# A change to a kernel

A Trainium2 kernel in raw Bass. Each change is traced through the code before it is run; then its result is given, and at the end why.

## The inputs

From the reference program:

~~~python
kernel_name = 'mk_perceiver_d1_seqx_r2_e9bed4'
~~~

The reference program's inputs, by name, type and shape:

~~~text
x: float32 [4, 128, 512]
ctx_1024: float32 [4, 2048, 512]
L0_xattn_Wq: float32 [512, 1024]
L0_xattn_bq: float32 [1024]
L0_xattn_Wk: float32 [512, 1024]
L0_xattn_bk: float32 [1024]
L0_xattn_Wv: float32 [512, 1024]
L0_xattn_bv: float32 [1024]
L0_xattn_Wo: float32 [1024, 512]
L0_xattn_bo: float32 [512]
L0_attn_head_mask: float32 [16]
L0_attn_qkv_w: float32 [1536, 512]
L0_attn_qkv_b: float32 [1536]
L0_attn_fc_w: float32 [512, 512]
L0_attn_fc_b: float32 [512]
L0_ffn_sim_matrix: float32 [512, 16]
L0_ffn_gates: float32 [16]
L0_ffn_q_proj: float32 [16, 512, 128]
L0_ffn_k_proj: float32 [16, 512, 128]
L0_ffn_v_proj: float32 [16, 512, 128]
L0_ffn_o_proj: float32 [16, 128, 512]
~~~

## The kernel

This version passes the check below. Parts that the changes do not touch are left out, as marked.

~~~python
from contextlib import ExitStack
import concourse.bass as bass
from concourse import mybir
F32 = mybir.dt.float32
F32R = mybir.dt.float32r
ALU = mybir.AluOpType
ACT = mybir.ActivationFunctionType
AX = mybir.AxisListType
P = 128
BANK = 512
EPS = 1e-5
class Shapes:
    def __init__(self, x, ctx, gates):
        self.NB, self.TQ, self.D = x.shape
        self.S = ctx.shape[1]
        self.C = self.D // P
        self.E = gates.shape[0]
        self.H, self.HD = 16, 64
        self.HW = self.H * self.HD
        self.NP = self.H // 2
        self.SB = self.S // BANK
        self.NC = self.S // P
        self.HALF = self.NP // 2
LN_STEPS = ("stats_done", "mv_done", "var_done", "std_done", "rstd_done", "xn_done")
def make_identity(nc, pool, ident, sem):
    nc.gpsimd.memset(ident[:], 0.0).then_inc(sem, 1)
# ... lines 27 to 31 left out
def reach(eng, s, b, k):
    eng.wait_ge(s.sem, b * s.per + s.base + (k if s.base + k > 0 else 0))
class Count:
    def __init__(self, ctx, nc, name, per, base=1):
        self.sem, self.per, self.base = ctx.enter_context(nc.semaphore(name)), per, base
class Shared:
    def __init__(self, ctx, nc, Z):
        sb = lambda name, shape, dt=F32: ctx.enter_context(nc.sbuf_tensor(name, shape, dt))
        self.ident = sb("ident", [P, P])
        self.x2 = sb("x2", [P, Z.NB * Z.D])
        self.wv_at = nc.sbuf_base
# ... lines 43 to 50 stand in the diff
        self.rows_in = [ctx.enter_context(nc.semaphore(f"rows_in{i}")) for i in range(3)]
        self.tile_in = [ctx.enter_context(nc.semaphore(f"tile_in{i}")) for i in range(4)]
# ... lines 53 to 58 stand in the diff
        count = lambda name, per, base: Count(ctx, nc, name, per, base)
        self.ctxT = sb("ctxT", [P, 2, Z.C, Z.S], F32R)
        self.q = sb("q", [P, 2, 2, 2, P], F32R)
        self.wo = sb("wo", [P, Z.NP, Z.D])
        self.RING = 3 * Z.NC + 4
# ... lines 64 to 90 stand in the diff
    nc.scalar.copy(X.ctxT[:, 0, :, at:at + P], ps[:, bank].rearrange("p (c t) -> p c t", c=Z.C)).then_inc(X.chi_done.sem, 1)
def ctx_lo(nc, Z, X, ps, s, n, bank):
# ... lines 93 to 103 stand in the diff
        ps = ctx.enter_context(nc.psum_tensor("a_ps", [P, 8, BANK], F32))
        xs = M.x2[:].rearrange("p (b d) -> p b d", b=NB)
# ... lines 106 to 116 stand in the diff
        var, std, rstd = sb("var", [P, NB]), sb("std", [P, NB]), sb("rstd", [P, NB])
# ... lines 118 to 160 stand in the diff
            pool.dma_start(bo_b[:], bo.rearrange("(a d) -> a d", a=1).broadcast_to([P, D])).then_inc(bo_in, 16)
            make_identity(nc, pool, M.ident, id_ready)
            pool.wait_ge(bo_in, 16)
# ... lines 164 to 180 stand in the diff
            for b in range(NB):
                pe.wait_ge(ln[5], b + 1)
                if b >= 2:
                    pe.wait_ge(xT_done, b - 1)
                for c in range(C):
                    mm = nc.tensor.transpose(ps[:, XB + b % 2, c * P:(c + 1) * P], xn[:, b, c * P:(c + 1) * P], M.ident[:])
                mm.then_inc(xT_psum, 1)
# ... lines 188 to 194 stand in the diff
                for j in pairs:
                    if j == 0:
                        pe.wait_ge(xT_done, NB)
                        for c in range(C):
                            pe.wait_ge(wq_in[c], 16)
                    if j >= 2:
                        pe.wait_ge(qlo_done, j - 1)
                    for c in range(C):
# ... lines 203 to 250 stand in the diff
            layer_norm_apply(nc, dve, xs, xn, (mv, var, std, rstd), ln, NB)
            for b in range(NB):
                dve.wait_ge(xT_psum, b + 1)
                nc.vector.tensor_copy(xnT[:, :, b * P:(b + 1) * P],
                                      ps[:, XB + b % 2].rearrange("p (c t) -> p c t", c=C)).then_inc(xT_done, 1)
            dve.wait_ge(bq_in, 16)
            for units, chunks, pairs in TURNS:
                for n in chunks:
                    dve.wait_ge(X.chi_done.sem, n + 1)
# ... lines 260 to 272 stand in the diff
        ready(b)
        nc.vector.bn_stats(stats[:, b], xs[:, b]).then_inc(stats_done, 1)
    for b in range(NB):
        dve.wait_ge(stats_done, b + 1)
        nc.vector.bn_aggr(mv[:, b], stats[:, b]).then_inc(mv_done, 1)
def layer_norm_apply(nc, dve, xs, xn, tiles, sems, NB):
    mv, var, std, rstd = tiles
    _, mv_done, var_done, std_done, rstd_done, xn_done = sems
    dve.wait_ge(mv_done, NB)
    nc.vector.tensor_scalar(var[:], mv[:, :, 1], EPS, None, ALU.add).then_inc(var_done, 1)
    dve.wait_ge(std_done, 1)
    nc.vector.reciprocal(rstd[:], std[:]).then_inc(rstd_done, 1)
    dve.wait_ge(rstd_done, 1)
# ... lines 286 to 292 stand in the diff
    LAG_SCORE, LAG_EXP, LAG_WEIGH = 1, 5, 6
    LAST = STEPS + LAG_WEIGH
    ROUNDS = 2 * SB
    KB, QB, TB, OB = 0, 2, 3, 5
    issued = {t: [] for t in range(LAST + 1)}
    for c in range(NC):
        issued[c // 2].append(("v", 0, c))
        issued[HALF * SB + 3 + c // 4].append(("v", 1, c))
    chunks = iter([("ctx", s, n) for s in range(SB) for n in range(4)])
    for t, n in zip(range(STEPS - 3, LAST + 1), (3, 3, 3, 3, 2, 2)):
        issued[t] += [next(chunks) for _ in range(n)]
    issued[STEPS - 1].append(("wo", 0, 4))
    issued[STEPS + 1].append(("wo", 4, 6))
    issued[STEPS + 4].append(("wo", 6, 7))
    issued[LAST].append(("wo", 7, 8))
    ring_at = {item: at for at, item in enumerate(x for t in range(LAST + 1) for x in issued[t])}
# ... lines 309 to 314 stand in the diff
        ctxT, wk, wv, q, wo, ident = X.ctxT, M.wk, M.wv, X.q, X.wo, M.ident
        V = sb("V", [P, NC, BANK])
        kst = sb("kst", [P, 2, 2, BANK], F32R)
        prob = sb("prob", [P, 2, 2, S])
        pT = sb("pT", [P, 2, 4, P])
        attnT = sb("attnT", [P, NP, P])
        bkT = sb("bkT", [P, NP])
# ... lines 322 to 330 left out
        sem = lambda name, per: Count(ctx, nc, "b_" + name, per)
        k_psum = sem("k_psum", STEPS)
        qk_psum = sem("qk_psum", 2 * STEPS)
        t_psum = sem("t_psum", NP * ROUNDS)
        pv_done = sem("pv_done", NP * ROUNDS)
        r_psum = sem("r_psum", NP)
        khi_done = sem("khi_done", 2 * STEPS)
        exp_done = sem("exp_done", 2 * STEPS)
        te_done = sem("te_done", NP * ROUNDS // 2)
        klo_done = sem("klo_done", 2 * STEPS)
        qk_out = sem("qk_out", 2 * STEPS)
        mt_done = sem("mt_done", NP)
        negm_done = sem("negm_done", NP)
        to_done = sem("to_done", NP * ROUNDS // 2)
        total_done = sem("total_done", NP)
        rinv_done = sem("rinv_done", NP)
        rb_done = sem("rb_done", NP)
        o_free = sem("o_free", NP)
        attn_done = sem("attn_done", NP)
        bias_in = ctx.enter_context(nc.semaphore("b_bias_in"))
        ring_psum, ring_out, chi_done = X.ring_psum, X.ring_out, X.chi_done
        def start(eng, *counts):
            for s in counts:
                eng.sem_inc(s.sem, 1)
        block = ctx.enter_context(nc.Block())
        @block.sync
        def _(sp):
# ... lines 358 to 390 stand in the diff
            def v_chunk(c, bank):
                pairs = [(0, 0), (0, 1), (1, 0)]
                for m, (a, w) in enumerate(pairs):
                    for k in range(C):
                        mm = nc.tensor.matmul(ps[:, bank], ctxT[:, a, k, c * P:(c + 1) * P], wv[:, w, k],
                                              start=m == 0 and k == 0, stop=m == 2 and k == C - 1)
                mm.then_inc(ring_psum.sem, 1)
            def project(t, first, last):
# ... lines 399 to 404 left out
                if last == len(terms):
                    mm.then_inc(k_psum.sem, 1)
            def score(b, t, h):
# ... lines 408 to 414 left out
                mm.then_inc(qk_psum.sem, 1)
# ... lines 416 to 436 left out
            def spread_rinv(b, i):
                reach(pe, rinv_done, b, i + 1)
                reach(pe, pv_done, b, (i + 1) * ROUNDS)
                for h in range(2):
                    mm = nc.tensor.matmul(ps[h * HD:(h + 1) * HD, OB, P:2 * P],
                                          rinv[:, i % 2, h:h + 1].broadcast_to([P, HD]), ident[:], start=True, stop=True)
                mm.then_inc(r_psum.sem, 1)
            def ring_item(b, item):
                (kind, g, n), at = item, ring_at[item]
                bank = VB + at % 2
# ... lines 447 to 459 stand in the diff
                    reach(pe, attn_done, b, n)
                    for i in range(g, n):
                        mm = nc.tensor.matmul(ps[:, bank], attnT[:, i], wo[:, i], start=i == g, stop=i == n - 1)
                    mm.then_inc(ring_psum.sem, 1)
            start(pe, k_psum, qk_psum, t_psum, pv_done, r_psum)
            with pe.Fori(0, NB) as b:
                for t in range(LAST + 1):
                    w = t - LAG_WEIGH
                    tail = t > STEPS
                    if 0 <= w < STEPS and not tail:
                        transpose_round(b, w // SB, w % SB * 2)
                        transpose_round(b, w // SB, w % SB * 2 + 1)
                    if t < STEPS:
# ... lines 473 to 479 stand in the diff
                        score(b, t - LAG_SCORE, 0)
                    if t < STEPS:
                        project(t, 6, 3 * C)
                    if 0 <= t - LAG_SCORE < STEPS:
                        score(b, t - LAG_SCORE, 1)
                    items = list(issued[t])
                    if 0 <= w < STEPS:
                        for half in range(2):
                            weigh_round(b, w // SB, w % SB * 2 + half)
                            if t >= STEPS:
                                if w + 1 < STEPS:
                                    transpose_round(b, (w + 1) // SB, (w + 1) % SB * 2 + half)
                                for item in items[:(len(items) + 1) // 2]:
                                    ring_item(b, item)
                                items = items[(len(items) + 1) // 2:]
                        if w % SB == SB - 1:
                            spread_rinv(b, w // SB)
                    for item in items:
# ... lines 498 to 504 stand in the diff
                    w = t - LAG_WEIGH
                    if 0 <= w < STEPS:
                        n = w // SB * ROUNDS + w % SB * 2
                        reach(act, t_psum, b, n + 1)
                        reach(act, pv_done, b, n - 1)
                        nc.scalar.copy(pT[:, 0], ps[:, TB].rearrange("p (m t) -> p m t", m=4)).then_inc(te_done.sem, 1)
                    e = t - LAG_EXP
                    if 0 <= e < STEPS:
# ... lines 513 to 516 left out
                        for h in range(2):
                            p = prob[:, i % 2, h, s * BANK:(s + 1) * BANK]
                            nc.scalar.activation(p, p, ACT.Exp, bias=negm[:, i % 2, h:h + 1], scale=SCALE,
                                                 accum_out=sums[:, i % 2, h, s:s + 1]).then_inc(exp_done.sem, 1)
                    if t < STEPS:
                        reach(act, k_psum, b, t + 1)
                        reach(act, qk_psum, b, 2 * (t - 1))
                        for h in range(2):
                            rows = slice(h * HD, (h + 1) * HD)
                            nc.scalar.activation(kst[rows, t % 2, h], ps[rows, KB + t % 2], ACT.Identity,
                                                 bias=bkT[rows, t // SB:t // SB + 1]).then_inc(khi_done.sem, 1)
                    for kind, g, n in issued[t]:
                        if kind == "ctx":
# ... lines 530 to 538 stand in the diff
                    w = t - LAG_WEIGH
                    if w >= SB and w % SB == 0:
                        i = w // SB - 1
                        reach(dve, r_psum, b, i + 1)
                        if i == 0:
                            reach(dve, ring_psum, b, 0)
                        nc.vector.tensor_copy(rb[:], ps[:, OB, P:2 * P]).then_inc(rb_done.sem, 1)
                        reach(dve, rb_done, b, i + 1)
                        reach(dve, attn_done, b, i)
                        nc.vector.tensor_tensor(scaled[:], ps[:, OB, 0:P], rb[:], ALU.mult).then_inc(o_free.sem, 1)
                        reach(dve, o_free, b, i + 1)
                        nc.vector.tensor_scalar(attnT[:, i], scaled[:], bvT[:, i:i + 1], None, ALU.add).then_inc(attn_done.sem, 1)
                    if 0 <= w < STEPS:
# ... lines 552 to 554 left out
                        nc.vector.tensor_copy(pT[:, 1], ps[:, TB + 1].rearrange("p (m t) -> p m t", m=4)).then_inc(to_done.sem, 1)
                    if 0 <= w < STEPS and w % SB == SB - 1:
                        i = w // SB
                        reach(dve, exp_done, b, 2 * SB * (i + 1))
                        nc.vector.tensor_reduce(total[:], sums[:, i % 2], AX.X, ALU.add).then_inc(total_done.sem, 1)
                        reach(dve, total_done, b, i + 1)
                        reach(dve, r_psum, b, i - 1)
                        nc.vector.reciprocal(rinv[:, i % 2], total[:]).then_inc(rinv_done.sem, 1)
                        reach(dve, rinv_done, b, i + 1)
                    e = t - LAG_SCORE
                    if 0 <= e < STEPS:
                        i, s = divmod(e, SB)
                        for h in range(2):
# ... lines 568 to 571 left out
                            nc.vector.tensor_scalar(prob[:, i % 2, h, s * BANK:(s + 1) * BANK], ps[:, QB], 1.0, None,
                                                    ALU.mult, ALU.max, accum_out=mx[:, i % 2, h, s:s + 1]).then_inc(qk_out.sem, 1)
                        if s == SB - 1:
                            reach(dve, qk_out, b, 2 * (e + 1))
                            nc.vector.tensor_reduce(mt[:], mx[:, i % 2], AX.X, ALU.max).then_inc(mt_done.sem, 1)
                            reach(dve, mt_done, b, i + 1)
                            nc.vector.tensor_scalar(negm[:, i % 2], mt[:], -SCALE, None, ALU.mult).then_inc(negm_done.sem, 1)
                            reach(dve, negm_done, b, i + 1)
                    if t < STEPS:
                        for h in range(2):
                            rows, other = slice(h * HD, (h + 1) * HD), slice((1 - h) * HD, (2 - h) * HD)
                            reach(dve, khi_done, b, 2 * t + h + 1)
                            nc.vector.scalar_tensor_tensor(kst[other, t % 2, h], ps[rows, KB + t % 2],
                                                           bkT[rows, t // SB:t // SB + 1], kst[rows, t % 2, h].bitcast(F32),
                                                           ALU.add, ALU.subtract).then_inc(klo_done.sem, 1)
                    for item in issued[t]:
                        (kind, g, n), at = item, ring_at[item]
                        bank = VB + at % 2
                        if kind == "ctx":
                            reach(dve, chi_done, b, 4 * g + n + 1)
                            ctx_lo(nc, Z, X, ps, g, n, bank)
                            continue
                        reach(dve, ring_psum, b, at + 1)
                        if kind == "v":
                            reach(dve, pv_done, b, 0 if g == 0 else (HALF - 1) * ROUNDS + n // 2 + 1)
                            nc.vector.tensor_copy(V[:, n], ps[:, bank]).then_inc(ring_out.sem, 1)
                        else:
# ... lines 599 to 604 stand in the diff
    for t in ((0, 1), (2,), ())[part]:
        for r in range(G):
            sp.dma_start(M.w_rows[r * SELF_HD:(r + 1) * SELF_HD, t * G:(t + 1) * G],
                         qkv_w.rearrange("(g r t d) c -> r t d g c", g=G, r=G, t=3)[r, t]).then_inc(M.rows_in[part], 16)
    if part == 2:
        sp.dma_start(M.w_rows[:, 3 * G:], fc_w.rearrange("(m p) c -> p m c", p=P)).then_inc(M.rows_in[part], 16)
def load_tile(sp, Z, M, projections, m):
    t, eg = divmod(m, 4)
    for i in range(4):
        if t < 3:
            dst = M.w_tiles[:, m % 4, i].rearrange("p (e h) -> p e h", e=4)
            src = projections[t][eg * 4:(eg + 1) * 4, i * P:(i + 1) * P].rearrange("e p h -> p e h")
        else:
            dst, src = M.w_tiles[:, m % 4, i], projections[t][eg * 4 + i]
        sp.dma_start(dst, src).then_inc(M.tile_in[m % 4], 16)
def self_attention(nc, Z, M, head_mask, qkv_b, fc_b, gates, projections):
    NB, C, D = Z.NB, Z.C, Z.D
    H, HD = 16, SELF_HD
    G = P // HD
    TILES = 4 * G
    ORDER = [t * G + g for g in range(G) for t in range(2)] + list(range(2 * G, TILES))
    TOK = NB * P
    U = NB * G
    LAG = 4
    BUFS = 6
    WB, XB, LB, PB, AB, VB, FB = 0, 4, 0, 2, 4, 6, 7
    with ExitStack() as ctx:
        sb = lambda name, shape, dt=F32: ctx.enter_context(nc.sbuf_tensor("c_" + name, shape, dt))
        sem = lambda name: ctx.enter_context(nc.semaphore("c_" + name))
        ps = ctx.enter_context(nc.psum_tensor("c_ps", [P, 8, BANK], F32))
        x2 = M.x2[:].rearrange("p (b d) -> p b d", b=NB)
        ident = M.ident
        whi, wlo = sb("whi", [P, C, 4 * D], F32R), sb("wlo", [P, C, 4 * D], F32R)
# ... lines 638 to 657 left out
        wt_psum, whi_done, wlo_done = sem("wt_psum"), sem("whi_done"), sem("wlo_done")
        xT_psum, xhi_done, xlo_done = sem("xT_psum"), sem("xhi_done"), sem("xlo_done")
        hm_done, qk_psum, qk_done = sem("hm_done"), sem("qk_psum"), sem("qk_done")
        egate_done, gate_done = sem("egate_done"), sem("gate_done")
        v_psum, vb_done, v_done = sem("v_psum"), sem("vb_done"), sem("v_done")
        l_psum, max_done, exp_done = sem("l_psum"), sem("max_done"), sem("exp_done")
        rinv_done, norm_done = sem("rinv_done"), sem("norm_done")
# ... lines 665 to 670 left out
        def _(sp):
# ... lines 672 to 675 left out
        def _(pool):
# ... lines 677 to 683 left out
            pool.dma_start(fb_b[:], fc_b.rearrange("(a d) -> a d", a=1).broadcast_to([P, D])).then_inc(small_in, 16)
# ... lines 685 to 689 left out
            for b in range(NB):
                pool.wait_ge(ln[5], b + 1)
                nc.gpsimd.tensor_tensor(x2[:, b], x2[:, b], fb_b[:], ALU.add).then_inc(x1b_done, 1)
            for u in range(U):
                pool.wait_ge(rinv_done, u + 1)
# ... lines 695 to 697 left out
        def _(pe):
            def weight_tile(m):
# ... lines 700 to 702 left out
                if m >= 4:
                    pe.wait_ge(wlo_done, m - 3)
# ... lines 705 to 713 left out
            W, XT = (whi, wlo), (xhi, xlo)
            def project_qk(j):
                g, t = divmod(j, 2)
                pe.wait_ge(wlo_done, j + 1)
# ... lines 718 to 720 left out
                passes(ps[:, XB + j % 2], lambda i, c: W[i][:, c, tile:tile + P], lambda i, c: XT[i][:, c]
                       ).then_inc(qk_psum, 1)
            def project_v(b):
                pe.wait_ge(wlo_done, 3 * G)
                if b >= 2:
                    pe.wait_ge(vb_done, b - 1)
                passes(ps[:, VB + b % 2], lambda i, c: XT[i][:, c, b * P:(b + 1) * P],
                       lambda i, c: W[i][:, c, 2 * D:3 * D]).then_inc(v_psum, 1)
            def logits(u):
                b, r = divmod(u, G)
                rows = slice(r * HD, (r + 1) * HD)
                if u == 0:
                    pe.wait_ge(qk_done, 2 * G)
                    pe.wait_ge(wlo_done, TILES)
                if u >= 2:
                    pe.wait_ge(exp_done, u - 1)
# ... lines 737 to 757 left out
            def out_product(b):
# ... lines 759 to 761 left out
                passes(ps[:, FB], lambda i, c: A[i][:, b % 2, c], lambda i, c: W[i][:, c, 3 * D:]).then_inc(fc_psum, 1)
# ... lines 763 to 777 left out
            for s in range(U + LAG + 2):
# ... lines 779 to 786 left out
                b, at = divmod(s - LAG - 1 - G, G)
# ... lines 788 to 790 left out
        def _(act):
# ... lines 792 to 806 left out
            for s in range(U + LAG + 2):
                if s < U:
# ... lines 809 to 811 left out
                    for g in range(G):
                        ins = nc.scalar.activation(prob[:, s % BUFS, g], ps[:, LB + s % 2, g * P:(g + 1) * P], ACT.Exp,
# ... lines 814 to 826 left out
        def _(dve):
# ... lines 828 to 860 left out
            for s in range(U + LAG + 2):
# ... lines 862 to 883 left out
                b, at = divmod(s - LAG - 1 - G, G)
# ... lines 885 to 897 left out
def expert_attention(nc, Z, M, sim_matrix, projections, out):
    NB, C, D = Z.NB, Z.C, Z.D
# ... lines 900 to 904 left out
    TOK = NB * P
# ... lines 906 to 913 left out
    with ExitStack() as ctx:
        sb = lambda name, shape, dt=F32: ctx.enter_context(nc.sbuf_tensor("d_" + name, shape, dt))
        sem = lambda name: ctx.enter_context(nc.semaphore("d_" + name))
        ps = ctx.enter_context(nc.psum_tensor("d_ps", [P, 8, BANK], F32))
        x2 = M.x2[:].rearrange("p (b d) -> p b d", b=NB)
        raw, ident, ln, mv = M.w_tiles, M.ident, M.ln, M.mv
        whi = sb("whi", [P, 2, C, BANK], F32R)
        wlo = sb("wlo", [P, 2, C, BANK], F32R)
# ... lines 922 to 948 left out
        whi_done, wlo_done = sem("whi_done"), sem("wlo_done")
# ... lines 950 to 954 left out
        s_psum, max_done, exp_done, prob_done = sem("s_psum"), sem("max_done"), sem("exp_done"), sem("prob_done")
# ... lines 956 to 960 left out
        def _(sp):
# ... lines 962 to 969 left out
        def _(pool):
# ... lines 971 to 983 left out
        def _(pe):
# ... lines 985 to 1064 left out
        def _(act):
# ... lines 1066 to 1076 left out
            nc.scalar.copy(sm_split[:, :, :E], sm[:]).then_inc(smhi_done, 1)
# ... lines 1078 to 1090 left out
            for m in range(2, ALL):
                if m == ATTEND + 3:
                    for b in range(NB):
                        act.wait_ge(max_done, b + 1)
                        nc.scalar.activation(prob[:, b], prob[:, b], ACT.Exp, bias=nmx[:, b:b + 1], scale=SCALE,
                                             accum_out=sums[:, b:b + 1]).then_inc(exp_done, 1)
                if m == TILES:
                    act.wait_ge(pT_psum, 1)
                    nc.scalar.copy(probT[:], ps[:, PTB].rearrange("p (b t) -> p b t", b=NB)).then_inc(pT_done, 1)
                if m == TILES + 1:
                    for b in range(NB):
                        act.wait_ge(ao_psum, b + 1)
                        nc.scalar.copy(aohi[:, b], ps[:, HB[b], :P]).then_inc(aohi_done, 1)
                weight_hi(m)
        @block.vector
        def _(dve):
            V = nc.vector
            count = [0]
            def step(ins):
                count[0] += 1
                ins.then_inc(chain, 1)
                dve.wait_ge(chain, count[0])
            def weight_lo(m):
                dve.wait_ge(whi_done, m + 1)
                V.tensor_tensor(wlo[:, m % 2], raw[:, m % 4], whi[:, m % 2].bitcast(F32), ALU.subtract).then_inc(wlo_done, 1)
            def tokens_lo(b):
                dve.wait_ge(hhi_done, b + 1)
                V.tensor_tensor(hlo[:, :, b * P:(b + 1) * P], ps[:, HB[b]].rearrange("p (c t) -> p c t", c=C),
                                hhi[:, :, b * P:(b + 1) * P].bitcast(F32), ALU.subtract).then_inc(hlo_done, 1)
# ... lines 1120 to 1125 left out
            V.tensor_tensor(sm_split[:, :, E:], sm[:], sm_split[:, :, :E].bitcast(F32), ALU.subtract).then_inc(smlo_done, 1)
# ... lines 1127 to 1129 left out
            V.tensor_scalar(norm[:, 1, NB:], ps[:, SIMB, :E], NORM_EPS, None, ALU.add).then_inc(norm_done, 1)
            dve.wait_ge(square_done, NB)
            V.tensor_scalar(norm[:, 1, :NB], norm[:, 0, :NB], NORM_EPS, None, ALU.add).then_inc(norm_done, 1)
# ... lines 1133 to 1136 left out
            for b in range(NB):
                ins = V.scalar_tensor_tensor(lg0[:, b], lgs[:, b], norm[:, 3, b:b + 1],
# ... lines 1139 to 1163 left out
            V.tensor_tensor(g[:, 10], g[:, 12], wide(g1[:, 5]), ALU.subtract).then_inc(gsub_done, 1)
# ... lines 1165 to 1170 left out
            def use_product(m, b):
# ... lines 1172 to 1176 left out
                for j in range(EG):
                    e = eg * EG + j
                    y, w = ps[:, YB + n % 4, j * HD:(j + 1) * HD], rw[:, b, e:e + 1]
                    if eg == 0:
                        ins = V.tensor_scalar(acc[:, t, b, j], y, w, None, ALU.mult)
                    else:
                        ins = V.scalar_tensor_tensor(acc[:, t, b, j], y, w, acc[:, t, b, j], ALU.mult, ALU.add)
                    ins.then_inc(y_used, 1)
            def attention_lo(b):
                dve.wait_ge(aohi_done, b + 1)
                V.tensor_tensor(aolo[:, b], ps[:, HB[b], :P], aohi[:, b].bitcast(F32), ALU.subtract).then_inc(aolo_done, 1)
# ... lines 1188 to 1197 left out
            def normalise():
                dve.wait_ge(exp_done, NB)
# ... lines 1200 to 1203 left out
            for m in range(TILES):
# ... lines 1205 to 1217 left out
                if eg == NG - 1 and t < 2:
                    dve.wait_ge(y_used, EG * NB * (m + 1))
                    V.tensor_reduce(qkv[:, t], acc[:, t].rearrange("p b j h -> p b h j"), AX.X, ALU.add).then_inc(qkv_done, 1)
            for n, (m, b, e) in enumerate(OUTS):
# ... lines 1222 to 1226 left out
                V.scalar_tensor_tensor(x2[:, b], ps[:, YB + n % 4], rw[:, b, w:w + 1], x2[:, b],
                                       ALU.mult, ALU.add).then_inc(o_used, 1)
                if n == 1:
                    attention_lo(NB - 1)
NAMES = ['x', 'ctx_1024', 'L0_xattn_Wq', 'L0_xattn_bq', 'L0_xattn_Wk', 'L0_xattn_bk', 'L0_xattn_Wv', 'L0_xattn_bv',
         'L0_xattn_Wo', 'L0_xattn_bo', 'L0_attn_head_mask', 'L0_attn_qkv_w', 'L0_attn_qkv_b', 'L0_attn_fc_w',
         'L0_attn_fc_b', 'L0_ffn_sim_matrix', 'L0_ffn_gates', 'L0_ffn_q_proj', 'L0_ffn_k_proj', 'L0_ffn_v_proj',
         'L0_ffn_o_proj']
def perceiver_layer(nc, x, ctx_1024, Wq, bq, Wk, bk, Wv, bv, Wo, bo, head_mask, qkv_w, qkv_b, fc_w, fc_b,
# ... lines 1236 to 1251 stand in the diff
def kernel(**inputs):
    import numpy as np
    import concourse.bacc as bacc
# ... lines 1255 to 1257 left out
    for name in NAMES:
        a = np.ascontiguousarray(inputs[name])
        arrays[f"in_{name}"] = a
        args.append(nc.dram_tensor(f"in_{name}", a.shape, mybir.dt.from_np(a.dtype), kind="ExternalInput").ap())
# ... lines 1262 to 1265 left out
~~~

## The check

Each version is built for the chip and then run in the instruction-level simulator with its race detector on. The run must end, and the outputs must be finite and agree with the reference within bounds. A version can fail by a data race, a semaphore race, a deadlock, NaN or inf, wrong values, a read of memory that it has not written, or a refusal by the build. The simulator fills memory that was never written with NaN and refuses most reads of bytes that still belong to an earlier tile. The race detector takes semaphore waits and drains, with what follows from them, as order. Queue order serves between TensorE's matmuls and transposes, except in the row-tile case below; on another engine it does not order a compute instruction's write after an earlier compute instruction's read, whatever the distance. It also counts as data races, when nothing orders them, two engines on one PSUM bank and 32-partition quadrant, reads included; two matmuls from different row tiles of one tiling mode into one bank and quadrant; and two Pool instructions in which different Q7 cores both read or both write the same 16 partitions, the cores being counted from each operand's start partition. A wait on an engine's compute instruction covers its earlier compute instructions. Most reads of SBUF or PSUM bytes last written under another tensor's name are refused, padding included.

## Change 1, to the kernel above

~~~diff
--- before.py
+++ after.py
@@ -43,8 +43,7 @@
         self.wv = sb("wv", [P, 2, Z.C, BANK], F32R)
         self.wk_at = nc.sbuf_base
         self.wk = sb("wk", [P, 2, 2, Z.C, P], F32R)
-        self.craw_at = nc.sbuf_base
-        self.craw = sb("craw", [P, 2, 2, Z.D])
+        self.stage = sb("stage", [P, STAGE_SLOTS, Z.D])
         self.w_rows = alias(nc, "w_rows", [P, 4 * Z.C, Z.D], self.wv_at)
         self.w_tiles = alias(nc, "w_tiles", [P, 4, Z.C, BANK], self.wv_at)
         assert nc.sbuf_base == self.wv_at + 4 * 4 * Z.C * Z.D
@@ -53,6 +52,31 @@
         self.gate = sb("gate", [P, 4, Z.E])
         self.stats, self.mv = sb("stats", [P, Z.NB, 6]), sb("mv", [P, Z.NB, 2])
         self.ln = [ctx.enter_context(nc.semaphore("e_" + n)) for n in LN_STEPS]
+STAGE_SLOTS = 4
+class Stage:
+    def __init__(self, ctx, nc, Z):
+        wv = lambda g: [("wv", g, c) for c in range(Z.C)]
+        self.items = ([("wk", 2), ("wk", 3)] + wv(1) + [("wk", i) for i in range(4, Z.NP)] + wv(0)
+                      + [("ctx", n) for n in range(Z.NC // 2)] + [("wk", 0), ("wk", 1)])
+        self.pos, self.owner, self.count, loads = {}, [], {}, [0] * STAGE_SLOTS
+        for item in self.items:
+            self.pos[item] = len(self.owner)
+            self.owner += [item] * (2 if item[0] == "ctx" else 1)
+            slot = self.slot(item)
+            loads[slot] += 16
+            self.count[item] = loads[slot]
+        assert len(self.owner) % STAGE_SLOTS == 0
+        self.filled = [Count(ctx, nc, f"stage_in{i}", loads[i], 0) for i in range(STAGE_SLOTS)]
+        splits = [item for item in self.items if item[0] != "ctx"]
+        self.split_at = {item: n for n, item in enumerate(splits)}
+        self.SPLITS = len(splits)
+        self.hi_done = Count(ctx, nc, "split_hi", self.SPLITS)
+        self.lo_done = Count(ctx, nc, "split_lo", self.SPLITS)
+    def slot(self, item):
+        return self.pos[item] % STAGE_SLOTS
+    def split_count(self, item):
+        early = item in (("wk", 0), ("wk", 1)) or item[:2] == ("wv", 0)
+        return self.split_at[item] + 1 - (self.SPLITS if early else 0)
 class CrossShared:
     def __init__(self, ctx, nc, Z):
         sb = lambda name, shape, dt=F32: ctx.enter_context(nc.sbuf_tensor(name, shape, dt))
@@ -64,27 +88,28 @@
         self.ring_psum = count("ring_psum", self.RING, Z.NC)
         self.ring_out = count("ring_out", self.RING, Z.NC)
         self.chi_done = count("chi_done", Z.NC, Z.NC)
-        self.wk_in = [count(f"wk_in{i}", 16 * Z.NP // 2, 0) for i in range(2)]
         self.q_in = [count(f"q_in{i}", 4 * 16 * Z.NP // 2, 0) for i in range(2)]
-        self.wv_in = count("wv_in", 32, 0)
-        self.craw_in = [count(f"craw_in{i}", 16 * Z.SB, 16 * Z.SB) for i in range(2)]
+        self.stage = Stage(ctx, nc, Z)
         self.wo_in = count("wo_in", 0, 0)
 VB = 6
-def load_ctx(sp, Z, M, X, ctx_in, b, n):
-    sp.dma_start(M.craw[:, n % 2], ctx_in[b, n * 2 * P:(n + 1) * 2 * P].rearrange("(n p) d -> p n d", p=P)
-                 ).then_inc(X.craw_in[n % 2].sem, 16)
-def load_pair(sp, Z, M, X, wk_s, q_s, b, i):
-    sp.dma_start(M.wk[:, i % 2].bitcast(F32), wk_s[i]).then_inc(X.wk_in[i % 2].sem, 16)
+def load_ctx(sp, Z, M, ctx_in, b, n, sem):
+    sp.dma_start(M.stage[:, ctx_slot(n):ctx_slot(n) + 2], ctx_in[b, n * 2 * P:(n + 1) * 2 * P].rearrange("(n p) d -> p n d", p=P)
+                 ).then_inc(sem, 16)
+def ctx_slot(n):
+    return 2 * ((n + 1) % 2)
+def load_q(sp, Z, X, q_s, b, i):
     for half in range(2):
         for h in range(2):
             sp.dma_start(X.q[half * Z.HD:(half + 1) * Z.HD, i % 2, h].bitcast(F32),
                          q_s[:, i, h * Z.HD:(h + 1) * Z.HD, b * P:(b + 1) * P].rearrange("l d t -> d l t")
                          ).then_inc(X.q_in[i % 2].sem, 16)
-def load_wv(sp, M, X, wv_s, g):
-    sp.dma_start(M.wv[:].bitcast(F32), wv_s[g]).then_inc(X.wv_in.sem, 16)
+def split_parts(Z, M, item, raw):
+    if item[0] == "wk":
+        return raw.rearrange("p (k n) -> p k n", k=Z.C), M.wk[:, item[1] % 2, 0], M.wk[:, item[1] % 2, 1]
+    return raw, M.wv[:, 0, item[2]], M.wv[:, 1, item[2]]
 def ctx_transpose(nc, Z, M, X, ps, s, n, bank):
     for c in range(Z.C):
-        mm = nc.tensor.transpose(ps[:, bank, c * P:(c + 1) * P], M.craw[:, n // 2, n % 2, c * P:(c + 1) * P], M.ident[:])
+        mm = nc.tensor.transpose(ps[:, bank, c * P:(c + 1) * P], M.stage[:, ctx_slot(2 * s + n // 2) + n % 2, c * P:(c + 1) * P], M.ident[:])
     mm.then_inc(X.ring_psum.sem, 1)
 def ctx_hi(nc, Z, X, ps, s, n, bank):
     at = (4 * s + n) * P
@@ -93,11 +118,12 @@
     at = (4 * s + n) * P
     nc.vector.tensor_tensor(X.ctxT[:, 1, :, at:at + P], ps[:, bank].rearrange("p (c t) -> p c t", c=Z.C),
                             X.ctxT[:, 0, :, at:at + P].bitcast(F32), ALU.subtract).then_inc(X.ring_out.sem, 1)
-def prepare(nc, Z, M, X, x, ctx_in, Wq, bq, Wk, Wv, bo, wk_s, wv_s, q_s):
+def prepare(nc, Z, M, X, x, ctx_in, Wq, bq, Wk, Wv, bo, q_s):
     NB, C, NP, D, HW, NC = Z.NB, Z.C, Z.NP, Z.D, Z.HW, Z.NC
     TOK = NB * P
-    W = 2 * C
+    SPLITS = [("wk", 0), ("wk", 1)] + [("wv", 0, c) for c in range(C)]
     XB, QB, CB = 0, 2, 4
+    QBUFS = 4
     with ExitStack() as ctx:
         sb = lambda name, shape, dt=F32: ctx.enter_context(nc.sbuf_tensor("a_" + name, shape, dt))
         sem = lambda name: ctx.enter_context(nc.semaphore("a_" + name))
@@ -106,11 +132,9 @@
         xn = sb("xn", [P, NB, D])
         xnT = sb("xnT", [P, C, TOK])
         wq = sb("wq", [P, C, HW])
-        w = sb("w", [P, 4, HW])
-        whi = sb("whi", [P, 2, HW], F32R)
-        wlo = sb("wlo", [P, 2, HW], F32R)
-        qhi = sb("qhi", [P, 2, TOK], F32R)
-        qlo = sb("qlo", [P, 2, TOK], F32R)
+        w = sb("w", [P, len(SPLITS), BANK])
+        qhi = sb("qhi", [P, QBUFS, TOK], F32R)
+        qlo = sb("qlo", [P, QBUFS, TOK], F32R)
         bqT = sb("bqT", [P, NP])
         bo_b = sb("bo_b", [P, D])
         stats, mv = sb("stats", [P, NB, 6]), sb("mv", [P, NB, 2])
@@ -118,43 +142,34 @@
         id_ready = sem("id_ready")
         x_in, bq_in, bo_in = sem("x_in"), sem("bq_in"), sem("bo_in")
         wq_in = [sem(f"wq_in{c}") for c in range(C)]
-        w_in = [sem(f"w_in{i}") for i in range(4)]
+        wk_in, wv_in, ctx_sem = sem("wk_in"), sem("wv_in"), [sem("ctx_in0"), sem("ctx_in1")]
         ln = [sem(n) for n in ("stats_done", "mv_done", "var_done", "std_done", "rstd_done", "xn_done")]
         xT_psum, xT_done = sem("xT_psum"), sem("xT_done")
         q_psum, qhi_done, qlo_done = sem("q_psum"), sem("qhi_done"), sem("qlo_done")
         whi_done, wlo_done = sem("whi_done"), sem("wlo_done")
-        w_stored = [sem("w_stored0"), sem("w_stored1")]
-        wv_stored = sem("wv_stored")
-        q_stored = [sem("q_stored0"), sem("q_stored1")]
+        q_stored = [sem(f"q_stored{i}") for i in range(QBUFS)]
         block = ctx.enter_context(nc.Block())
-        TURNS = [([0], [], []), ([1], [], [0]), ([2], [], [1]), ([3], [0, 1], [2]), ([4], [2, 3], [3]), ([5], [4, 5, 6], [4]),
-                 ([6], [7, 8, 9], [5]), ([7], [10, 11, 12], [6]), ([], [13, 14, 15], [7])]
+        TURNS = [([], [], [0]), ([0], [0, 1], [1]), ([1], [2, 3], [2]), ([2], [4, 5], [3]), ([3], [6, 7], [4]),
+                 ([4], [8, 9], [5]), ([5], [10, 11, 12], [6]), ([], [13, 14, 15], [7])]
         @block.sync
         def _(sp):
             sp.dma_start(xs, x.rearrange("b t d -> t b d")).then_inc(x_in, 16)
             for c in range(C):
                 sp.dma_start(wq[:, c], Wq[c * P:(c + 1) * P]).then_inc(wq_in[c], 16)
-            for n in range(C):
-                sp.dma_start(w[:, n % 4], Wk[n * P:(n + 1) * P]).then_inc(w_in[n % 4], 16)
-            for n in range(NC // 2):
-                if n >= 2:
-                    sp.wait_ge(X.ring_psum.sem, 2 * (n - 1))
-                load_ctx(sp, Z, M, X, ctx_in, 0, n)
-                if n == 1:
-                    for m in range(C):
-                        sp.wait_ge(wlo_done, m + 1)
-                        sp.dma_start(w[:, m], Wv[m * P:(m + 1) * P]).then_inc(w_in[m], 16)
-            sp.wait_ge(w_stored[0], 16 * C)
-            sp.wait_ge(w_stored[1], 16 * C)
+            load_ctx(sp, Z, M, ctx_in, 0, 0, ctx_sem[0])
+            for j in range(2):
+                sp.dma_start(w[:, j].rearrange("p (k n) -> p k n", k=C),
+                             Wk[:, j * P:(j + 1) * P].rearrange("(k p) n -> p k n", p=P)).then_inc(wk_in, 16)
+            load_ctx(sp, Z, M, ctx_in, 0, 1, ctx_sem[1])
+            sp.dma_start(w[:, 2:], Wv[:, :BANK].rearrange("(c p) n -> p c n", p=P)).then_inc(wv_in, 16)
+            for n in range(2, NC // 2):
+                sp.wait_ge(X.ring_psum.sem, 2 * (n - 1))
+                load_ctx(sp, Z, M, ctx_in, 0, n, ctx_sem[n % 2])
             for i in range(2):
                 sp.wait_ge(q_stored[i], 32)
-                load_pair(sp, Z, M, X, wk_s, q_s, 0, i)
-            sp.wait_ge(wlo_done, W)
-            sp.sem_inc(X.wv_in.sem, 16)
-            sp.wait_ge(wv_stored, 32 * C)
-            for i in range(2):
-                sp.wait_ge(w_stored[i], 32 * C)
-                sp.wait_ge(q_stored[i], 16 * NP)
+                load_q(sp, Z, X, q_s, 0, i)
+            for s in q_stored:
+                sp.wait_ge(s, 32 * NP // QBUFS)
         @block.gpsimd
         def _(pool):
             pool.dma_start(bqT[:], bq.rearrange("(j p) -> p j", p=P), allow_slow_non_contiguous=True).then_inc(bq_in, 16)
@@ -164,17 +179,10 @@
             for b in range(NB):
                 pool.wait_ge(ln[5], b + 1)
                 nc.gpsimd.tensor_tensor(xs[:, b], xs[:, b], bo_b[:], ALU.add)
-            for units, _, pairs in TURNS:
-                for j in pairs:
-                    pool.wait_ge(qlo_done, j + 1)
-                    pool.dma_start(q_s[0, j], qhi[:, j % 2].bitcast(F32)).then_inc(q_stored[j % 2], 16)
-                    pool.dma_start(q_s[1, j], qlo[:, j % 2].bitcast(F32)).then_inc(q_stored[j % 2], 16)
-                for m in units:
-                    n, c = divmod(m, C)
-                    if n == 1:
-                        pool.wait_ge(wlo_done, m + 1)
-                        for hl in range(2):
-                            pool.dma_start(wv_s[0, :, hl, c], M.wv[:, hl, c].bitcast(F32)).then_inc(wv_stored, 16)
+            for j in range(NP):
+                pool.wait_ge(qlo_done, j + 1)
+                for hl, src in enumerate((qhi, qlo)):
+                    pool.dma_start(q_s[hl, j], src[:, j % QBUFS].bitcast(F32)).then_inc(q_stored[j % QBUFS], 16)
         @block.tensor
         def _(pe):
             pe.wait_ge(id_ready, 2)
@@ -188,7 +196,7 @@
             for _, chunks, pairs in TURNS:
                 for n in chunks:
                     if n % 2 == 0:
-                        pe.wait_ge(X.craw_in[n // 2 % 2].sem, 16 * (n // 4 + 1))
+                        pe.wait_ge(ctx_sem[n // 2 % 2], 16 * (n // 4 + 1))
                     if n >= 4:
                         pe.wait_ge(X.ring_out.sem, n - 3)
                     ctx_transpose(nc, Z, M, X, ps, n // 4, n % 4, CB + n % 4)
@@ -203,48 +211,25 @@
                         mm = nc.tensor.matmul(ps[:, QB + j % 2, :TOK], wq[:, c, j * P:(j + 1) * P], xnT[:, c, :],
                                               start=c == 0, stop=c == C - 1)
                     mm.then_inc(q_psum, 1)
-        def weight_parts(m):
-            n, c = divmod(m, C)
-            if n == 0:
-                return [(slice(0, HW), whi[:, m % 2], wlo[:, m % 2])]
-            return [(slice(0, BANK), M.wv[:, 0, c], M.wv[:, 1, c]),
-                    (slice(BANK, HW), whi[:, m % 2, :BANK], wlo[:, m % 2, :BANK])]
         @block.scalar
         def _(act):
-            def store_w(m):
-                n, c = divmod(m, C)
-                act.wait_ge(wlo_done, m + 1)
-                for hl, src in enumerate((whi, wlo)):
-                    if n == 0:
-                        act.dma_start(wk_s[:, :, hl, c].rearrange("j p n -> p j n"),
-                                      src[:, m % 2].bitcast(F32).rearrange("p (j n) -> p j n", j=NP)
-                                      ).then_inc(w_stored[m % 2], 16)
-                    else:
-                        act.dma_start(wv_s[1, :, hl, c], src[:, m % 2, :BANK].bitcast(F32)).then_inc(w_stored[m % 2], 16)
             act.wait_ge(ln[2], 1)
             nc.scalar.activation(std[:], var[:], ACT.Sqrt).then_inc(ln[3], 1)
             act.wait_ge(bq_in, 16)
-            made = []
-            for units, chunks, pairs in TURNS + [([], [], [])]:
+            for units, chunks, pairs in TURNS:
                 for n in chunks:
                     act.wait_ge(X.ring_psum.sem, n + 1)
                     ctx_hi(nc, Z, X, ps, n // 4, n % 4, CB + n % 4)
                 for j in pairs:
                     act.wait_ge(q_psum, j + 1)
-                    if j >= 2:
-                        act.wait_ge(q_stored[j % 2], 32 * (j // 2))
-                    nc.scalar.activation(qhi[:, j % 2], ps[:, QB + j % 2, :TOK], ACT.Identity,
+                    if j >= QBUFS:
+                        act.wait_ge(q_stored[j % QBUFS], 32 * (j // QBUFS))
+                    nc.scalar.activation(qhi[:, j % QBUFS], ps[:, QB + j % 2, :TOK], ACT.Identity,
                                          bias=bqT[:, j:j + 1]).then_inc(qhi_done, 1)
                 for m in units:
-                    act.wait_ge(w_in[m % 4], 16 * (m // 4 + 1))
-                    if m >= 2:
-                        act.wait_ge(w_stored[m % 2], 32 * (m // 2))
-                    for cols, hi, _ in weight_parts(m):
-                        ins = nc.scalar.copy(hi, w[:, m % 4, cols])
-                    ins.then_inc(whi_done, 1)
-                for m in made:
-                    store_w(m)
-                made = units
+                    act.wait_ge(*(wk_in, 32) if SPLITS[m][0] == "wk" else (wv_in, 16))
+                    raw, hi, _ = split_parts(Z, M, SPLITS[m], w[:, m])
+                    nc.scalar.copy(hi, raw).then_inc(whi_done, 1)
         @block.vector
         def _(dve):
             layer_norm_stats(nc, dve, xs, lambda b: dve.wait_ge(x_in, 16), stats, mv, ln, NB)
@@ -260,13 +245,12 @@
                     ctx_lo(nc, Z, X, ps, n // 4, n % 4, CB + n % 4)
                 for j in pairs:
                     dve.wait_ge(qhi_done, j + 1)
-                    nc.vector.scalar_tensor_tensor(qlo[:, j % 2], ps[:, QB + j % 2, :TOK], bqT[:, j:j + 1],
-                                                   qhi[:, j % 2].bitcast(F32), ALU.add, ALU.subtract).then_inc(qlo_done, 1)
+                    nc.vector.scalar_tensor_tensor(qlo[:, j % QBUFS], ps[:, QB + j % 2, :TOK], bqT[:, j:j + 1],
+                                                   qhi[:, j % QBUFS].bitcast(F32), ALU.add, ALU.subtract).then_inc(qlo_done, 1)
                 for m in units:
                     dve.wait_ge(whi_done, m + 1)
-                    for cols, hi, lo in weight_parts(m):
-                        ins = nc.vector.tensor_tensor(lo, w[:, m % 4, cols], hi.bitcast(F32), ALU.subtract)
-                    ins.then_inc(wlo_done, 1)
+                    raw, hi, lo = split_parts(Z, M, SPLITS[m], w[:, m])
+                    nc.vector.tensor_tensor(lo, raw, hi.bitcast(F32), ALU.subtract).then_inc(wlo_done, 1)
 def layer_norm_stats(nc, dve, xs, ready, stats, mv, sems, NB):
     stats_done, mv_done = sems[:2]
     for b in range(NB):
@@ -286,7 +270,7 @@
     for b in range(NB):
         nc.vector.tensor_scalar(xn[:, b], xs[:, b], mv[:, b, 0:1], rstd[:, b:b + 1],
                                 ALU.subtract, ALU.mult).then_inc(xn_done, 1)
-def cross_attention(nc, Z, M, X, ctx_in, bk, bv, Wo, wk_s, wv_s, q_s, late_loads):
+def cross_attention(nc, Z, M, X, ctx_in, Wk, bk, Wv, bv, Wo, q_s, late_loads):
     NB, C, NP, S, SB, NC, D, HD, HALF = Z.NB, Z.C, Z.NP, Z.S, Z.SB, Z.NC, Z.D, Z.HD, Z.HALF
     SCALE = HD ** -0.5
     STEPS = NP * SB
@@ -309,6 +293,16 @@
     RING = X.RING
     assert len(ring_at) == RING and RING % 2 == 0
     ctx_index = lambda s, n: ring_at[("ctx", s, n)]
+    T = X.stage
+    splits = {t: [] for t in range(LAST + 1)}
+    for i in range(2, NP):
+        splits[SB * (i - 1) + 1].append(("wk", i))
+    for c in range(C):
+        splits[2 * SB + 1 + c].append(("wv", 1, c))
+        splits[STEPS - 6 + c // 2].append(("wv", 0, c))
+    splits[LAST - 2].append(("wk", 0))
+    splits[LAST - 1].append(("wk", 1))
+    assert [x for t in splits for x in splits[t]] == list(T.split_at)
     with ExitStack() as ctx:
         sb = lambda name, shape, dt=F32: ctx.enter_context(nc.sbuf_tensor("b_" + name, shape, dt))
         ps = ctx.enter_context(nc.psum_tensor("b_ps", [P, 8, BANK], F32))
@@ -358,33 +352,42 @@
             sp.dma_start(wo[:], Wo.rearrange("(j p) n -> p j n", p=P)).then_inc(X.wo_in.sem, 16)
             sp.dma_start(bkT[:], bk.rearrange("(j p) -> p j", p=P), allow_slow_non_contiguous=True).then_inc(bias_in, 16)
             sp.dma_start(bvT[:], bv.rearrange("(j p) -> p j", p=P), allow_slow_non_contiguous=True).then_inc(bias_in, 16)
+            def free_slots(b, item):
+                at, width = T.pos[item], 2 if item[0] == "ctx" else 1
+                for p in range(at - STAGE_SLOTS, at - STAGE_SLOTS + width):
+                    old, ago = T.owner[p], 1 if p < 0 else 0
+                    if old[0] == "ctx":
+                        reach(sp, ring_psum, b, ctx_index(old[1] // 2, old[1] % 2 * 2 + 1) + 1 - ago * RING)
+                    else:
+                        reach(sp, T.lo_done, b, T.split_at[old] + 1 - ago * T.SPLITS)
+            def load_stage(b, item):
+                free_slots(b, item)
+                slot = T.slot(item)
+                if item[0] == "ctx":
+                    load_ctx(sp, Z, M, ctx_in, min(b + 1, NB - 1), item[1], T.filled[slot].sem)
+                elif item[0] == "wk":
+                    src = Wk[:, item[1] * P:(item[1] + 1) * P].rearrange("(k p) n -> p k n", p=P)
+                    sp.dma_start(M.stage[:, slot].rearrange("p (k n) -> p k n", k=C), src).then_inc(T.filled[slot].sem, 16)
+                else:
+                    _, g, c = item
+                    sp.dma_start(M.stage[:, slot], Wv[c * P:(c + 1) * P, g * BANK:(g + 1) * BANK]
+                                 ).then_inc(T.filled[slot].sem, 16)
+            q_after = {("wv", 1, 1): 2, ("wv", 1, 2): 3, ("wk", 5): 4, ("wk", 7): 5, ("wv", 0, 1): 6, ("wv", 0, 2): 7,
+                       ("ctx", 1): 8, ("ctx", 5): 9}
             for b in range(NB):
                 last = b == NB - 1
-                for i in range(2, NP):
-                    reach(sp, k_psum, b, SB * (i - 1))
-                    reach(sp, qk_psum, b, 2 * SB * (i - 1))
-                    load_pair(sp, Z, M, X, wk_s, q_s, b, i)
-                    if i == 3:
-                        reach(sp, ring_psum, b, NC)
-                        load_wv(sp, M, X, wv_s, 1)
-                reach(sp, ring_psum, b, 2 * NC)
-                if last:
-                    late_loads(sp, 0)
-                else:
-                    load_wv(sp, M, X, wv_s, 0)
-                for n in range(NC // 2):
-                    if n >= 2:
-                        reach(sp, ring_psum, b, ctx_index((n - 2) // 2, (n - 2) % 2 * 2 + 1) + 1)
-                    load_ctx(sp, Z, M, X, ctx_in, min(b + 1, NB - 1), n)
-                    if n == 6:
-                        reach(sp, k_psum, b, STEPS)
-                        reach(sp, qk_psum, b, 2 * STEPS)
-                        if last:
-                            late_loads(sp, 1)
-                        else:
-                            for i in range(2):
-                                load_pair(sp, Z, M, X, wk_s, q_s, b + 1, i)
+                for item in T.items:
+                    load_stage(b, item)
+                    i = q_after.get(item)
+                    if i is not None and not (last and i >= NP):
+                        reach(sp, qk_psum, b, 2 * SB * (i - 1))
+                        load_q(sp, Z, X, q_s, b + i // NP, i % NP)
+                    if item == ("ctx", 1) and last:
+                        reach(sp, T.lo_done, b, T.split_at["wv", 0, C - 1] + 1)
+                        late_loads(sp, 0)
+            reach(sp, T.lo_done, NB - 1, T.SPLITS)
             reach(sp, ring_psum, NB - 1, ctx_index(SB - 1, 3) + 1)
+            late_loads(sp, 1)
             late_loads(sp, 2)
         @block.tensor
         def _(pe):
@@ -447,13 +450,14 @@
                 reach(pe, ring_out, b, at - 1)
                 if kind == "v":
                     if n == 0:
-                        reach(pe, X.wv_in, b, 16 * (g + 1))
+                        reach(pe, T.lo_done, b, T.split_count(("wv", g, C - 1)))
                     if g == 0 and n % 4 == 0:
                         reach(pe, ring_out, b, ctx_index(n // 4, 3) + 1 - RING)
                     v_chunk(n, bank)
                 elif kind == "ctx":
                     if n % 2 == 0:
-                        reach(pe, X.craw_in[n // 2], b, 16 * (g + 1))
+                        half = ("ctx", 2 * g + n // 2)
+                        reach(pe, T.filled[T.slot(half)], b, T.count[half])
                     ctx_transpose(nc, Z, M, X, ps, g, n, bank)
                 else:
                     pe.wait_ge(X.wo_in.sem, 16)
@@ -473,7 +477,7 @@
                         if t < SB:
                             reach(pe, ring_out, b, ctx_index(t, 3) + 1 - RING)
                         if t % SB == 0:
-                            reach(pe, X.wk_in[t // SB % 2], b, 16 * (t // SB // 2 + 1))
+                            reach(pe, T.lo_done, b, T.split_count(("wk", t // SB)))
                         reach(pe, klo_done, b, 2 * (t - 1))
                         project(t, 0, 6)
                     if 0 <= t - LAG_SCORE < STEPS:
@@ -498,7 +502,16 @@
                         ring_item(b, item)
         @block.scalar
         def _(act):
-            start(act, khi_done, exp_done, te_done)
+            def split_hi(b, item):
+                slot = T.slot(item)
+                reach(act, T.filled[slot], b, T.count[item])
+                if item[0] == "wk":
+                    reach(act, k_psum, b, SB * (item[1] - 1 if item[1] >= 2 else NP - 1 + item[1]))
+                else:
+                    reach(act, ring_psum, b, ring_at["v", 1 - item[1], NC - 1] + 1)
+                raw, hi, _ = split_parts(Z, M, item, M.stage[:, slot])
+                nc.scalar.copy(hi, raw).then_inc(T.hi_done.sem, 1)
+            start(act, khi_done, exp_done, te_done, T.hi_done)
             act.wait_ge(bias_in, 32)
             with act.Fori(0, NB) as b:
                 for t in range(LAST + 1):
@@ -530,9 +543,12 @@
                             at = ctx_index(g, n)
                             reach(act, ring_psum, b, at + 1)
                             ctx_hi(nc, Z, X, ps, g, n, VB + at % 2)
+                    for item in splits[t]:
+                        split_hi(b, item)
         @block.vector
         def _(dve):
-            start(dve, klo_done, qk_out, mt_done, negm_done, to_done, total_done, rinv_done, rb_done, o_free, attn_done)
+            start(dve, klo_done, qk_out, mt_done, negm_done, to_done, total_done, rinv_done, rb_done, o_free, attn_done,
+                  T.lo_done)
             dve.wait_ge(bias_in, 32)
             with dve.Fori(0, NB) as b:
                 for t in range(LAST + 1):
@@ -599,6 +615,10 @@
                             reach(dve, ring_out, b, at)
                             rows = M.x2[:, bass.ds(b * D, D)]
                             nc.vector.tensor_tensor(rows, ps[:, bank], rows, ALU.add).then_inc(ring_out.sem, 1)
+                    for item in splits[t]:
+                        reach(dve, T.hi_done, b, T.split_at[item] + 1)
+                        raw, hi, lo = split_parts(Z, M, item, M.stage[:, T.slot(item)])
+                        nc.vector.tensor_tensor(lo, raw, hi.bitcast(F32), ALU.subtract).then_inc(T.lo_done.sem, 1)
 SELF_HD = 32
 def load_rows(sp, Z, M, qkv_w, fc_w, part):
     G = P // SELF_HD
@@ -1236,16 +1256,14 @@
                     sim_matrix, gates, q_proj, k_proj, v_proj, o_proj, out):
     Z = Shapes(x, ctx_1024, gates)
     scratch = lambda name, shape: nc.dram_tensor(name, shape, F32, kind="Internal").ap()
-    wk_s = scratch("wk_s", [Z.NP, P, 2, Z.C, P])
-    wv_s = scratch("wv_s", [2, P, 2, Z.C, BANK])
     q_s = scratch("q_s", [2, Z.NP, P, Z.NB * P])
     projections = (q_proj, k_proj, v_proj, o_proj)
     with ExitStack() as ctx:
         M = Shared(ctx, nc, Z)
         with ExitStack() as inner:
             X = CrossShared(inner, nc, Z)
-            prepare(nc, Z, M, X, x, ctx_1024, Wq, bq, Wk, Wv, bo, wk_s, wv_s, q_s)
-            cross_attention(nc, Z, M, X, ctx_1024, bk, bv, Wo, wk_s, wv_s, q_s,
+            prepare(nc, Z, M, X, x, ctx_1024, Wq, bq, Wk, Wv, bo, q_s)
+            cross_attention(nc, Z, M, X, ctx_1024, Wk, bk, Wv, bv, Wo, q_s,
                             lambda sp, part: load_rows(sp, Z, M, qkv_w, fc_w, part))
         self_attention(nc, Z, M, head_mask, qkv_b, fc_b, gates, projections)
         expert_attention(nc, Z, M, sim_matrix, projections, out)
~~~

### Trace

1. Hunks in order.
- `craw` becomes `stage` [P,4,D]; `craw_at` goes.
- `Stage` adds four `filled` semaphores, `hi_done` and `lo_done`; `wk_in`, `wv_in` and `craw_in` go.
- `load_ctx` uses `ctx_slot`; `load_q` replaces `load_pair`.
- `prepare` splits only wk 0, wk 1 and wv 0. It has four q buffers, no `wk_s`/`wv_s` scratch, and new TURNS.
- `cross_attention` gains a `splits` schedule, a new sync loop, new PE waits, and split work on ScalarE and VectorE.
- `perceiver_layer` drops the scratch tensors.

2. Sizes. TURNS has 16 chunks, 8 pairs and BANK 512, so NC=16, SB=4, NP=8, C=4, STEPS=32, LAST=38, RING=52. The stage is 4*512*4 = 8192 B, as `craw` was. With wv at 16384 and wk at 8192 the assert's 32768 holds. In `prepare`, w falls from 16384 to 12288 B and whi/wlo (16384 B) go. qhi/qlo grow by at most 8192 B, since TOK fits a bank. Space shrinks.

3. Positions: wk2 0, wk3 1, wv1 2-5, wk4..7 6-9, wv0 10-13, ctx0 14-15 up to ctx7 28-29, wk0 30, wk1 31. That is 32 in all, divisible by 4. Does `ctx_slot` agree with `slot`? ctx0 gives 14%4=2 against 2*(1%2)=2; ctx1 gives 0 and 0; ctx7 gives 0 and 0. They agree. The splits come at t=5 wk2; 9 wk3, then wv1,0; 10-12 the rest of wv1; 13, 17, 21, 25 wk4..7; 26, 26, 27, 27 wv0; 36, 37 wk0, wk1. The order equals `list(T.split_at)`, so the assert holds.

4. Prepare, first trips. The w tile gets Wk columns 0 and 1 as [P,4,128] and Wv as [P,4,512]. `wk_in` 32 and `wv_in` 16 are full totals. `split_parts` writes M.wk[:, i%2, 0/1] as [P,C,P] and M.wv[:, 0/1, c]: the indices match the tensor shapes. Units 0..5 cover the six SPLITS. ctx2 waits `ring_psum` 2 (chunks 0, 1, the same slots) and ctx7 waits 12 (chunks 10, 11 = ctx5). Chunk n waits ctx_sem[n//2%2] at 16*(n//4+1): chunk 4 wants the second load of ctx_sem[0], which is ctx2.

5. Can a q buffer be overwritten while its store runs? At j=4 ScalarE waits q_stored[0] >= 32, both stores of j=0; VectorE follows through `qhi_done`. The sync queue's final 32*8/4 = 64 on each semaphore covers every q_s write before later reads. Can j=4's stores fill the count of 32? They are issued only after that wait, so they cannot.

6. Removed waits: `w_stored`, `wv_stored` and the sync `wlo_done` guarded scratch that no longer exists. At b=0 PE waits `split_count(("wv",0,3))` = 14-16 = -2, so `reach` asks for 0+1, met by `start`. This leaves the prepare-to-cross order to the end of the prepare block. That order already carries Pool's `xs` addition, which has no increment and is read by VectorE later. The halves were also written in `prepare` under the names wk and wv.

7. Negative counts at b=1: k=-2 and -1 become 0, so the wait is 17, all 16 splits of b=0 plus the start. It is stricter than needed. Can it lock? wk0 at t=36 needs `k_psum` 28, wk1 at t=37 needs 32, and their loads need ctx6 consumed; all lie in b=0. No b=1 work is required first.

8. Stage reuse. wk2 (pos 0, p=-4) waits for ctx7: ctx(3,3) has ring index 49, k = 50-52 = -2, so at b=1 52+16-2 = 66, which equals 16+50. wv1,2 waits lo of wk2 (b*16+2); ctx0 waits wv0,0 and wv0,1; ctx2 waits ctx(0,1); wk0 and wk1 wait ctx6's second chunk. `lo_done` also covers ScalarE's raw read, since VectorE waited `hi_done`. Each `filled[slot]` therefore has one load in flight. For ctx0 `T.count` is 64: wv1,0, wk4, wv0,0, ctx0. The Trainium skill's DMA page warns that two in-flight DMAs on one semaphore can satisfy a wait early; here each next load follows consumption.

9. Weight reuse. Writing wk i waits `k_psum` 4*(i-1), so pairs up to i-2 are done: wk2 4, wk7 24. wk0 waits 28 (pair 6, same half) and wk1 32. PE had waited `lo_done` for the older pair, so ScalarE's hi write also follows VectorE's read of the old hi. VectorE's lo write follows `hi_done`. wv1 waits ring 16 (v0 done), and wv0 waits the last v1 chunk. PE's `lo_done` waits come before v chunk 0 and at each t%SB==0.

10. Deadlock through the serial sync queue. q2 waits `qk_psum` 8 (PE t=4). q3 waits 16 (PE t=8, needing wk2 split at 5). wv1,3 then needs wk3's split at 9 and is used at 12. q4 waits 24 (PE t=12), ahead of wk6. q5 waits 32 (t=16, needing wk4 split at 13, already loaded). q6 waits 40 (t=20, wk5). q7 waits 48 (t=24, wk6); wv0,3 then waits wk7 at 25 and is used at 27.

11. Tail of the same queue. ctx0 waits splits at 26 and is needed at 29. ctx1 waits 27. q8 waits 56 (PE t=28). ctx5 waits chunk 7 (t=31) and is needed at 32. q9 waits 64, the score at t=32, which precedes that step's ring items and needs nothing behind it. ctx6 waits chunk 9 (t=32) and is needed at 33; ctx7 waits chunk 11 and is needed at 34. wk0 and wk1 wait chunk 13 (t=33) and are used at 36 and 37. Every dependency points backwards.

12. q buffers: pair i overwrites i-2 after `qk_psum` 8*(i-1), all its scores. i=8 and 9 give buffers 0 and 1 for b+1, skipped on the last b.

13. Late loads: part 0 is w_rows 0-7, exactly wv, after lo of wv0,3, which follows the v1 readers. Part 1 is wk, after all 16 splits, wk1 having waited `k_psum` 32. Part 2 is the stage, after splits and ctx(3,3). The useless last-batch splits thus finish before w_rows overwrites them.

14. Legality: ScalarE copies SBUF F32 into F32R, VectorE subtracts two SBUF operands both starting at partition 0, and the DMAs keep dtype F32. `*(wk_in, 32) if ... else ...` is a valid call argument. Lines that might still name `craw` outside the diff are not visible.

15. Weighing: no fault was found. The riskiest access is the in-place refill of wk/wv under a running PE, closed by `reach(act, k_psum, ...)` and `reach(act, ring_psum, ...)` in `split_hi`; stage refill is closed by `free_slots`. The forecast is a pass, the remaining risk being unseen lines.

Verdict before the run: it passes the check (chance of passing: 87 in 100).

### Result

The version passed the check.

## Why change 1 passed

A near version failed with a data race:

~~~text
RaceCondition: Single-core race (core 0)
WRITE(stage) without proper synchronization with prior op READ(stage) which is DVE instruction #146, but this WRITE is only synchronized with DVE instructions through #145. The current op is SDMA packets on HWDGE queue of SP (qSPDynamicHW) engines 0,1,2,3,4,5,6,7,8,9,10,11,12,13,14,15 (#48 on engine 0).
Prior Instruction I-4342 : DVE TensorTensor wait:S[split_hi]>=R[DVE_tmp_4339] out=[dt.float32r@wv_set+3584:[[4096, 128], [1, 512]]] in=[dt.float32@stage_set+512:[[2048, 128], [1, 512]], dt.float32@wv_set+1536:[[4096, 128], [1, 512]]] op=AluOpType.subtract  update:S[split_lo]++1
[cut]
~~~

From that version to this one:

~~~diff
--- before.py
+++ after.py
@@ -299,8 +299,9 @@
         splits[SB * (i - 1) + 1].append(("wk", i))
     for c in range(C):
-        splits[2 * SB + 2 + c].append(("wv", 1, c))
+        splits[2 * SB + 1 + c].append(("wv", 1, c))
         splits[STEPS - 6 + c // 2].append(("wv", 0, c))
     splits[LAST - 2].append(("wk", 0))
     splits[LAST - 1].append(("wk", 1))
+    assert [x for t in splits for x in splits[t]] == list(T.split_at)
     with ExitStack() as ctx:
         sb = lambda name, shape, dt=F32: ctx.enter_context(nc.sbuf_tensor("b_" + name, shape, dt))
~~~

The order in which the engines run the splits had to match the order in which `Stage` counts them. `free_slots` waits on `lo_done` at `T.split_at[old] + 1`, a position among the non-ctx items of `T.items`, while the engines follow `splits[t]`. The count names the right read only if both lists agree.

Here `splits[2 * SB + 1 + c]` puts the four wv group 1 splits at t=9 to 12. At t=9 wk3 comes first, and wk4 follows at 13. That is the item order, and the added `assert` holds it.

In the near version `2 * SB + 2 + c` puts the last of them at t=13, where wk4 was appended earlier. VectorE then ran wk4 sixth and ("wv", 1, 3) seventh, so a wait for six splits was met by wk4.

The message fits. The prior read has `stage_set+512` (slot 1), input `wv_set+1536` and output `wv_set+3584`: the high and low parts of c=3. The write was synchronized through DVE #145, and the read is #146. The writer is likely wk7's load, the next user of slot 1.

The deciding rule comes from the check and the message: a DMA write over bytes that a compute instruction read earlier needs a wait covering that read, or a drain with what follows from it.

On a chip. No chip run of this version is shown, and a pass in the simulator leaves that open.

The trace in hindsight. The forecast was right. Step 3 decided it: it laid out the splits by t, with wk3 before ("wv", 1, 0) at 9 and wk4 alone at 13, and compared them with `T.split_at`. Step 8 then relied on that for slot reuse, though it did not name the append order as the danger. One clause of step 6 is false: the sync queue's `wlo_done` waits did not guard scratch. `sp.wait_ge(wlo_done, m + 1)` guarded the refill of `w[:, m]` with Wv, and `sp.wait_ge(wlo_done, W)` held back the `wv_in` signal. They could go because `w` now has one buffer for each split and `wv_in` is replaced by `lo_done`. Step 6 also rested on the end of the prepare block as order, which no printed line shows; the pass settles that for the simulator. Step 14's doubt about left-out lines naming `craw` is settled too.

To carry over. Where one counting semaphore stands for a list of items, check that the engine's issue order, including items appended to the same step, equals the order the counts were numbered in.
